# A change to a kernel

A Trainium2 kernel in raw Bass. Each change is traced through the code before it is run; then its result is given, and at the end why.

## The inputs

From the reference program:

~~~python
kernel_name = 'mk_conv_attn_hybrid_d2_conv_nchw128_622d8a'
~~~

The reference program's inputs, by name, type and shape:

~~~text
x: float32 [32, 128, 28, 28]
L0_conv_w_shift1: float32 [128, 128, 3, 3]
L0_conv_w_add1: float32 [128, 128, 3, 3]
L0_conv_bn1_gamma: float32 [128]
L0_conv_bn1_beta: float32 [128]
L0_conv_w_shift2: float32 [128, 128, 3, 3]
L0_conv_w_add2: float32 [128, 128, 3, 3]
L0_conv_bn2_gamma: float32 [128]
L0_conv_bn2_beta: float32 [128]
L1_attn_W: float32 [384, 128]
L1_attn_b: float32 [384]
L1_ffn_router_w: float32 [128, 8]
L1_ffn_router_b: float32 [8]
L1_ffn_expert_w: float32 [8, 128, 128]
L1_ffn_expert_b: float32 [8, 128]
~~~

## The kernel

This version passes the check below. Parts that the changes do not touch are left out, as marked.

~~~python
import numpy as np
import concourse.bass as bass
from concourse import mybir
from contextlib import ExitStack
F32 = mybir.dt.float32
U32 = mybir.dt.uint32
ALU = mybir.AluOpType
ACT = mybir.ActivationFunctionType
AX = mybir.AxisListType
C = 128
H = W = 28
HP, WP = H + 2, W + 2
# ... lines 13 to 23 left out
PER_GROUP = C // GROUPS
JS = 2
STEPS = PER_GROUP // JS
ACT_TAPS = 4
ACT_SLOTS, DVE_SLOTS = 5, 6
TILES = (
# ... lines 30 to 37 left out
def plan():
# ... lines 39 to 41 left out
    first, last = [len(TILES[0])] * JS, [0] * JS
    for q in range(len(TILES[0])):
        quad = []
        for g in range(GROUPS):
# ... lines 46 to 56 left out
            first[p], last[p] = min(first[p], q), max(last[p], q)
# ... lines 58 to 62 left out
    return quads, act, dve, first, last
# ... lines 64 to 75 left out
    before = []
# ... lines 77 to 86 left out
def adder_layer(nc, name, chunks, load_chunk, norm, w_shift, w_add, store, stats_out):
    ctx = ExitStack()
    with ctx:
        def sb(n, shape, dt=F32):
            return ctx.enter_context(nc.sbuf_tensor(f"{name}_{n}", shape, dt))
        def sem(n):
            return ctx.enter_context(nc.semaphore(f"{name}_{n}"))
# ... lines 94 to 112 left out
        psum = ctx.enter_context(nc.psum_tensor(f"{name}_psum", [C, 8, 512], F32))
        dist = psum[:, 0:BANKS, 0:BANK_PIX]
        piece_ps = psum[:, BANKS, 0:PIECE_PIX]
# ... lines 116 to 149 left out
        def over_chunks(eng, body):
            if chunks > 2:
                with eng.Fori(0, chunks // 2 - 1) as i:
# ... lines 153 to 156 left out
        def over_steps(eng, first, last, step):
            with eng.Fori(first, last) as jj:
# ... lines 159 to 161 left out
        def _(sp):
            sp.dma_start(wraw, w_shift).then_inc(weights_in, 16)
            sp.dma_start(wadd[:].rearrange("p g j t -> p (g j t)"), w_add).then_inc(weights_in, 16)
            sp.sem_inc(stored, 16 * store.dmas)
# ... lines 166 to 169 left out
            def chunk_io(c, parity, last_pair):
# ... lines 171 to 174 left out
                sp.sem_inc(passed, 1)
# ... lines 176 to 180 left out
        def _(pool):
# ... lines 182 to 192 left out
            def normalise(c):
                if norm is None:
                    return
                scale, shift = norm
                x = inner(xin)
                pool.wait_ge(input_in, 16 * LOADS * (c + 1))
                pool.sem_inc(passed, 1)
                pool.tensor_scalar(x, x, scale, shift, ALU.mult, ALU.add).then_inc(normed, 1)
                pool.wait_ge(normed, c * NORM_STEPS + 1)
                pool.sem_inc(passed, 1)
                pool.tensor_scalar(x, x, 0.0, None, ALU.max).then_inc(normed, 1)
            def stage(c, jj):
                for p in range(JS):
                    pool.wait_ge(quads_done, (c * STEPS + jj) * QUADS + LAST_QUAD[p] + 1)
                    pool.sem_inc(passed, 1)
# ... lines 208 to 213 left out
            def chunk_help(c, parity, more):
# ... lines 215 to 221 left out
                src = window(y[parity], ACT_TAPS)
                for n in range(BOX_STEPS):
                    if n:
                        pool.wait_ge(boxed, c * BOX_STEPS + n)
                        src = rows_of(box[:, :])
                    pool.tensor_tensor(rows_of(box[:, :]), src, window(y[parity], ACT_TAPS + 1 + n), ALU.add)\
# ... lines 228 to 231 left out
        def _(dve):
            dve.sem_inc(dve_kept, N_DVE_BANKS)
            dve.sem_inc(counted, BANKS)
# ... lines 235 to 242 left out
            link(dve.scalar_tensor_tensor(wbit, wpow, float(np.sqrt(np.float32(2))), wmag, ALU.mult, ALU.is_lt))
            link(dve.scalar_tensor_tensor(wpow, wbit, 1.0, wpow, ALU.add, ALU.mult))
            link(dve.scalar_tensor_tensor(wpow, wmag, THRESHOLD, wpow, ALU.is_ge, ALU.mult))
# ... lines 246 to 248 left out
            link(dve.tensor_tensor(wflat, wraw, wpow, ALU.add))
            link(dve.tensor_reduce(wsum_taps[:, :], wadd[:, :, :, ACT_TAPS:TAPS].rearrange("p g j t -> p (g j) t"),
                                   axis=AX.X, op=ALU.add))
            dve.wait_ge(wsum_done, 1)
            link(dve.tensor_copy(wsum[:, :], psum[:, BANKS, 0:1]))
# ... lines 254 to 258 left out
            def body(c, parity, more, jj):
                u = c * STEPS + jj
                sums = 0
                for t, (q, p, g, taps) in enumerate(DVE_PLAN):
# ... lines 263 to 268 left out
                    for tap in taps[1:]:
# ... lines 270 to 272 left out
                        ins = dve.scalar_tensor_tensor(tile, window(y[parity], tap), w_now[:, p, g, tap:tap + 1], tile,
                                                       ALU.max, ALU.add)
# ... lines 275 to 279 left out
            def chunk_work(c, parity, more):
                dve.wait_ge(piece_kept, BANKS + c * STEPS)
                dve.sem_inc(passed, 1)
                over_steps(dve, 0, STEPS, lambda jj: body(c, parity, more, jj))
                for b in range(1, BANKS, 2):
                    dve.wait_ge(sums_done, c * BANKS + b + 1)
                    dve.tensor_scalar(box[:, b * BANK_PIX:(b + 1) * BANK_PIX], dist[:, b, :], wsum[:, 0:1], None, ALU.add)\
# ... lines 287 to 296 left out
        def _(act):
            def body(c, parity, jj):
                u = c * STEPS + jj
                for t, (q, p, g, (tap,)) in enumerate(ACT_PLAN):
# ... lines 301 to 303 left out
                    act.activation(rows_of(act_ring[:, ACT_SLOT[t], :]), window(y[parity], tap), ACT.Abs,
                                   bias=w_now[:, p, g, tap:tap + 1], scale=-1.0).then_inc(act_tiles, 1)
            def chunk_work(c, parity, more):
                act.wait_ge(piece_kept, BANKS + c * STEPS)
                act.sem_inc(passed, 1)
                over_steps(act, 0, STEPS, lambda jj: body(c, parity, jj))
                for b in range(0, BANKS, 2):
                    act.wait_ge(sums_done, c * BANKS + b + 1)
                    act.activation(box[:, b * BANK_PIX:(b + 1) * BANK_PIX], dist[:, b, :], ACT.Identity,
                                   bias=wsum[:, 0:1], scale=1.0).then_inc(act_kept, 1)
            act.sem_inc(act_kept, N_ACT_BANKS)
# ... lines 315 to 318 left out
        def _(pe):
            pe.sem_inc(quads_done, QUADS)
            pe.wait_ge(cleared, 8)
            pe.wait_ge(wstep, 10)
            pe.matmul(psum[:, BANKS, 0:1], wsum_taps[:, :], ones[:, 0:1], start=True, stop=True).then_inc(wsum_done, 1)
            pe.wait_ge(wstep, 11)
            def piece(ps, row0, rows):
                for tap in range(TAPS):
                    last = pe.matmul(rows_of(ps), wq[:, tap, :], window(xin, tap, row0, rows),
                                     start=(tap == 0), stop=(tap == TAPS - 1))
                last.then_inc(piece_done, 1)
            def input_ready(c):
                if norm is None:
# ... lines 332 to 337 left out
            def body(c, parity, more, jj):
                u = c * STEPS + jj
                for q, quad in enumerate(QUAD_PLAN):
# ... lines 341 to 349 left out
                    for b in range(BANKS):
                        for g, (t, is_act, p) in enumerate(quad):
                            tile = act_ring[:, ACT_SLOT[t], :] if is_act else dve_ring[:, DVE_SLOT[t], :]
                            last = pe.matmul(dist[PER_GROUP * g:PER_GROUP * (g + 1), b, :],
# ... lines 354 to 356 left out
                    last.then_inc(quads_done, 1)
# ... lines 358 to 370 left out
                              stop=True, skip_group_check=True).then_inc(sums_done, 1)
            over_chunks(pe, chunk_work)
TOK = H * W
TT = 112
NT = TOK // TT
# ... lines 376 to 381 stand in the diff
DEN_EPS = 1e-6
def batch_norm_scale(nc, name, stats, gamma, beta, scale, shift):
    with (
        nc.sbuf_tensor(f"{name}_mv", [C, 2], F32) as mv,
        nc.sbuf_tensor(f"{name}_gb", [C, 2], F32) as gb,
        nc.sbuf_tensor(f"{name}_half", [C, 1], F32) as half,
        nc.sbuf_tensor(f"{name}_rstd", [C, 1], F32) as rstd,
        nc.semaphore(f"{name}_params_in") as params_in,
        nc.semaphore(f"{name}_mv_ready") as mv_ready,
        nc.semaphore(f"{name}_half_ready") as half_ready,
        nc.semaphore(f"{name}_rstd_ready") as rstd_ready,
        nc.semaphore(f"{name}_scaled") as scaled,
        nc.Block() as block,
    ):
# ... lines 396 to 400 left out
        def _(pool):
            pool.memset(half[:], -0.5).then_inc(half_ready, 1)
            pool.wait_ge(half_ready, 1)
            pool.wait_ge(mv_ready, 2)
            pool.tensor_tensor(rstd[:], mv[:, 1:2], half[:], ALU.pow).then_inc(rstd_ready, 1)
        @block.vector
        def _(dve):
            dve.bn_aggr(mv[:], stats[:].rearrange("p n s -> p (n s)")).then_inc(mv_ready, 1)
            dve.wait_ge(mv_ready, 1)
            dve.tensor_scalar(mv[:, 1:2], mv[:, 1:2], BN_EPS, None, ALU.add).then_inc(mv_ready, 1)
            dve.wait_ge(rstd_ready, 1)
            dve.wait_ge(params_in, 32)
            dve.tensor_tensor(scale, gb[:, 0:1], rstd[:], ALU.mult).then_inc(scaled, 1)
            dve.wait_ge(scaled, 1)
            dve.tensor_tensor(shift, mv[:, 0:1], scale, ALU.mult).then_inc(scaled, 1)
            dve.wait_ge(scaled, 2)
            dve.tensor_tensor(shift, gb[:, 1:2], shift, ALU.subtract).then_inc(scaled, 1)
def token_layer(nc, images, conv_image, x_image, scale, shift, wqkv, b_qkv, b_v, router_w, router_b,
                expert_w, expert_b, out_image):
    ctx = ExitStack()
    with ctx:
        def sb(n, shape, dt=F32):
            return ctx.enter_context(nc.sbuf_tensor(f"t_{n}", shape, dt))
        def sem(n):
            return ctx.enter_context(nc.semaphore(f"t_{n}"))
        ident = sb("ident", [C, C])
        causal = sb("causal", [TT, TT])
        minus_half = sb("minus_half", [TT, NT])
        rank = sb("rank", [TT, E])
# ... lines 430 to 435 stand in the diff
        w_expert = sb("w_expert", [C, E * C])
        bias_expert = sb("bias_expert", [NT * E, NT * C])
        conv_in = sb("conv_in", [C, TOK])
        x_in = sb("x_in", [C, TOK])
        pre = sb("pre", [C, TOK])
# ... lines 441 to 447 left out
        norm_a_ch = sb("norm_a_ch", [C, TOK])
        low = [sb(f"low_{s}", [C, TOK]) for s in "qk"]
# ... lines 450 to 452 left out
        v_tok = sb("v_tok", [TT, NT, V1])
# ... lines 454 to 457 left out
        t2 = sb("t2", [TT, NT, C])
# ... lines 459 to 463 left out
        norm_b_ch = sb("norm_b_ch", [C, TOK])
        prob = sb("prob", [TT, NT, E])
        work = sb("work", [TT, NT, E])
        mask1 = sb("mask1", [TT, NT, E])
        mask2 = sb("mask2", [TT, NT, E])
# ... lines 469 to 474 stand in the diff
        def by_channels(bank):
            return [(slice(0, SPLIT), psum[:, bank, 0:SPLIT]), (slice(SPLIT, TOK), psum[:, bank + 1, 0:TOK - SPLIT])]
        def ch_tile(bank, t):
            return psum[:, bank + t // PER_BANK, (t % PER_BANK) * TT:(t % PER_BANK + 1) * TT]
        def by_tokens(bank):
            return psum[0:TT, bank:bank + 2, :].rearrange("p b (t c) -> p (b t) c", c=C)[:, 0:NT, :]
        def tok_tile(bank, t):
            return psum[0:TT, bank + t // PER_BANK, (t % PER_BANK) * C:(t % PER_BANK + 1) * C]
        def score_tile(t):
            return psum[0:TT, t // PER_BANK, (t % PER_BANK) * TT:(t % PER_BANK + 1) * TT]
        def state_tile(t):
            return psum[:, 2 + t // O_BANK, (t % O_BANK) * V1:(t % O_BANK + 1) * V1]
        def o_tile(t):
            return psum[0:TT, t // O_BANK, (t % O_BANK) * V1:(t % O_BANK + 1) * V1]
        def cols(t):
            return slice(t * TT, (t + 1) * TT)
        T01, B23, EXPERTS, B67 = 0, 2, 4, 6
        logits_ps = psum[0:TT, B67, 0:NT * E].rearrange("p (t e) -> p t e", e=E)
        gate_ps = psum[0:NT * E, B67 + 1, 0:TT]
        consts_in = sem("consts_in")
        const_made = sem("const_made")
        const_sum = sem("const_sum")
        loaded = sem("loaded")
        pre_ready = sem("pre_ready")
# ... lines 499 to 507 left out
        qk_ps = sem("qk_ps")
        low_ready = sem("low_ready")
        exp_ready = sem("exp_ready")
        qk_ready = sem("qk_ready")
        v_ps = sem("v_ps")
        v_ready = sem("v_ready")
# ... lines 514 to 524 left out
        rstd_b_ready = sem("rstd_b_ready")
        norm_b_ready = sem("norm_b_ready")
        norm_b_ps = sem("norm_b_ps")
        norm_b_ch_ready = sem("norm_b_ch_ready")
        logits_made = sem("logits_made")
        gate_step = sem("gate_step")
# ... lines 531 to 550 stand in the diff
            def load(n):
                sp.dma_start(conv_in[:, :], conv_image(n)).then_inc(loaded, 16)
                sp.dma_start(x_in[:, :], x_image(n)).then_inc(loaded, 16)
            def keep(n):
                sp.wait_ge(out_ch_ready, n + 2)
                sp.dma_start(out_image(n), out_ch[:, :]).then_inc(out_stored, 16)
            sp.sem_inc(out_stored, 16)
            load(0)
            sp.dma_start(w_qkv[:].rearrange("p s c -> p (s c)"), wqkv).then_inc(consts_in, 16)
            sp.dma_start(bias_qk[:, :], b_qkv).then_inc(consts_in, 16)
            sp.dma_start(bias_v[:, :], b_v).then_inc(consts_in, 16)
            sp.dma_start(w_router[:, :], router_w).then_inc(consts_in, 16)
            sp.dma_start(bias_router[:, :], router_b).then_inc(consts_in, 16)
            sp.dma_start(w_expert[:, :], expert_w).then_inc(consts_in, 16)
            sp.wait_ge(const_made, 8)
            for t in range(NT):
# ... lines 567 to 577 stand in the diff
        CONSTS = 16 * (6 + NT)
        @block.gpsimd
        def _(pool):
            pool.memset(ident[:], 0.0).then_inc(const_made, 1)
            pool.memset(causal[:], 1.0).then_inc(const_made, 1)
            pool.memset(minus_half[:], -0.5).then_inc(const_made, 1)
            pool.memset(bias_expert[:], 0.0).then_inc(const_made, 1)
            pool.memset(v_tok[:, :, C:V1], 1.0).then_inc(const_made, 1)
            pool.memset(rank[:], 1.0).then_inc(const_made, 1)
            pool.wait_ge(const_made, 6)
            pool.affine_select(out=ident[:], in_=ident[:], compare_op=ALU.not_equal, fill=1.0, base=0,
# ... lines 589 to 591 left out
            for e in range(E - 1):
                pool.memset(rank[:, e:e + 1], float(E - e)).then_inc(const_made, 1)
            def rstd(n, stat, mv, var, var_made, out, ready):
                pool.wait_ge(stat, 2 * NT * (n + 1))
                pool.sem_inc(passed, 1)
                pool.tensor_scalar(var[:], mv[:, :, 1], LN_EPS, None, ALU.add).then_inc(var_made, 1)
                pool.wait_ge(var_made, n + 1)
                pool.tensor_tensor(out[:], var[:], minus_half[:], ALU.pow).then_inc(ready, 1)
            def rstd_of_a(n):
# ... lines 601 to 610 stand in the diff
                dve.wait_ge(loaded, 32 * (n + 1))
                dve.scalar_tensor_tensor(pre[:, :], conv_in[:, :], scale, x_in[:, :], ALU.mult, ALU.add)\
                    .then_inc(pre_ready, 1)
            def stats(n, src, st, mv, stat):
                for t in range(NT):
                    dve.bn_stats(st[:, t, :], src[:, t, :]).then_inc(stat, 1)
                for t in range(NT):
                    if t == 0:
                        dve.wait_ge(stat, 2 * NT * n + NT)
                        dve.sem_inc(passed, 1)
                    dve.bn_aggr(mv[:, t, :], st[:, t, :]).then_inc(stat, 1)
            def normalise(src, mv, rstd, out, ready):
                for t in range(NT):
                    last = dve.tensor_scalar(out[:, t, :], src[:, t, :], mv[:, t, 0:1], rstd[:, t:t + 1],
                                             ALU.subtract, ALU.mult)
                last.then_inc(ready, 1)
            def a_stats(n):
                dve.wait_ge(t_tok_ready, n + 1)
                stats(n, t_tok, st_a, mv_a, stat_a)
# ... lines 630 to 641 stand in the diff
                    for at, ps in by_channels(bank):
                        last = dve.scalar_tensor_tensor(qk[s][:, at], ps, bias_qk1[:, s:s + 1], low[s][:, at],
                                                        ALU.add, ALU.max)
# ... lines 645 to 651 stand in the diff
                dve.wait_ge(score_ps, n + 1)
                mask = causal[:, :].rearrange("p (o c) -> p o c", o=1)
                for t, k in ((0, PER_BANK), (PER_BANK, NT - PER_BANK)):
                    last = dve.tensor_tensor(score[:, t:t + k, :],
                                             psum[0:TT, t // PER_BANK, 0:k * TT].rearrange("p (t c) -> p t c", c=TT),
                                             mask.broadcast_to((TT, k, TT)), ALU.mult)
                last.then_inc(score_ready, 1)
            def a_state(n):
                dve.wait_ge(state_ps, n + 1)
                dve.tensor_copy(state[:, 1, :], state_tile(0)).then_inc(state_step, 1)
                for t in range(2, NT):
                    dve.wait_ge(state_step, (NT - 1) * n + t - 1)
                    dve.tensor_tensor(state[:, t, :], state_tile(t - 1), state[:, t - 1, :], ALU.add)\
                        .then_inc(state_step, 1)
            def a_out(n):
                dve.wait_ge(o_ps, n + 1)
                full = psum[0:TT, 0:2, 0:O_BANK * V1].rearrange("p b (t c) -> p b t c", c=V1)[:, :, :, C:V1]
                dve.tensor_scalar(den[:, 0:6].rearrange("p (b t o) -> p b t o", b=2, o=1), full, DEN_EPS, None, ALU.add)\
                    .then_inc(den_step, 1)
                dve.tensor_scalar(den[:, 6:7], o_tile(6)[:, C:V1], DEN_EPS, None, ALU.add).then_inc(den_step, 1)
                dve.wait_ge(den_step, 3 * n + 2)
                dve.reciprocal(rden[:, :], den[:, 0:NT]).then_inc(den_step, 1)
                dve.wait_ge(den_step, 3 * n + 3)
                for t in range(NT):
                    last = dve.scalar_tensor_tensor(t2[:, t, :], o_tile(t)[:, 0:C], rden[:, t:t + 1], t_tok[:, t, :],
                                                    ALU.mult, ALU.add)
                last.then_inc(t2_ready, 1)
            def b_stats(n):
                dve.wait_ge(t2_ready, n + 1)
                stats(n, t2, st_b, mv_b, stat_b)
            def b_norm(n):
                dve.wait_ge(rstd_b_ready, n + 1)
                normalise(t2, mv_b, rstd_b, norm_b, norm_b_ready)
            def b_router(n):
                at = [0]
                def step(ins):
                    at[0] += 1
                    ins.then_inc(gate_step, 1)
                    dve.wait_ge(gate_step, GATE_STEPS * n + at[0])
                def per_expert(x):
                    return x.rearrange("p (t o) -> p t o", o=1).broadcast_to((TT, NT, E))
                ranks = rank[:, :].rearrange("p (o e) -> p o e", o=1).broadcast_to((TT, NT, E))
                biases = bias_router[:, :].rearrange("p (o e) -> p o e", o=1).broadcast_to((TT, NT, E))
                some, first, second, total = (top[:, i, :] for i in range(4))
                def highest(out, x):
                    step(dve.tensor_reduce(out, x[:, :, :], axis=AX.X, op=ALU.max))
                dve.wait_ge(logits_made, n + 1)
                step(dve.tensor_tensor(prob[:, :, :], logits_ps, biases, ALU.add))
                highest(some, prob)
                step(dve.tensor_tensor(prob[:, :, :], prob[:, :, :], per_expert(some), ALU.subtract))
                dve.wait_ge(prob_exp, n + 1)
                step(dve.tensor_reduce(total, prob[:, :, :], axis=AX.X, op=ALU.add))
                step(dve.reciprocal(total, total))
                step(dve.tensor_tensor(prob[:, :, :], prob[:, :, :], per_expert(total), ALU.mult))
                for value, mask in ((first, mask1), (second, mask2)):
                    highest(value, prob)
                    step(dve.tensor_tensor(work[:, :, :], prob[:, :, :], per_expert(value), ALU.is_equal))
                    step(dve.tensor_tensor(work[:, :, :], work[:, :, :], ranks, ALU.mult))
                    highest(some, work)
                    step(dve.tensor_tensor(mask[:, :, :], work[:, :, :], per_expert(some), ALU.is_equal))
                    if mask is mask1:
                        step(dve.scalar_tensor_tensor(prob[:, :, :], mask[:, :, :], -2.0, prob[:, :, :], ALU.mult, ALU.add))
                step(dve.tensor_tensor(total, first, second, ALU.add))
                step(dve.reciprocal(total, total))
                step(dve.tensor_tensor(first, first, total, ALU.mult))
                step(dve.tensor_tensor(second, second, total, ALU.mult))
                step(dve.tensor_tensor(gate[:, :, :], mask1[:, :, :], per_expert(first), ALU.mult))
                step(dve.tensor_tensor(work[:, :, :], mask2[:, :, :], per_expert(second), ALU.mult))
# ... lines 720 to 777 stand in the diff
                act.wait_ge(pre_ready, n + 1)
                act.activation(t_ch[:, :], pre[:, :], ACT.Relu, bias=shift, scale=1.0).then_inc(t_ch_ready, 1)
            def a_t_tok(n):
                act.wait_ge(t_ps, n + 1)
                act.copy(t_tok[:, :, :], by_tokens(T01)).then_inc(t_tok_ready, 1)
            def keep_channels(out, bank, made, at_least, ready):
                act.wait_ge(made, at_least)
                for at, ps in by_channels(bank):
                    last = act.copy(out[:, at], ps)
                last.then_inc(ready, 1)
# ... lines 788 to 796 stand in the diff
            def b_norm(n):
                keep_channels(norm_b_ch, B67, norm_b_ps, n + 1, norm_b_ch_ready)
            def b_prob(n):
                act.wait_ge(gate_step, GATE_STEPS * n + 3)
                act.activation(prob[:, :, :], prob[:, :, :], ACT.Exp).then_inc(prob_exp, 1)
# ... lines 802 to 834 stand in the diff
                pe.wait_ge(ready, at_least)
                for t in range(NT):
                    last = pe.transpose(ch_tile(bank, t), src[:, t, :], ident[0:TT, 0:TT])
                last.then_inc(made, 1)
            def to_tokens(src, bank, made):
                for t in range(NT):
                    last = pe.transpose(tok_tile(bank, t), src[:, cols(t)], ident[:, :])
                last.then_inc(made, 1)
            def a_t(n):
                pe.wait_ge(t_ch_ready, n + 1)
                if not isinstance(n, int) or n > 0:
                    pe.wait_ge(t2_ready, n)
                to_tokens(t_ch, T01, t_ps)
            def a_norm(n):
                to_channels(norm_a, B23, norm_a_ready, n + 1, norm_a_ps)
            def a_qk(n):
                pe.wait_ge(norm_a_ch_ready, n + 1)
                for s, bank in ((0, T01), (1, B23)):
                    for at, ps in by_channels(bank):
# ... lines 854 to 871 stand in the diff
            def a_out(n):
                pe.wait_ge(score_ready, n + 1)
                pe.wait_ge(state_step, (NT - 1) * (n + 1))
                for t in range(NT):
                    last = pe.matmul(o_tile(t), score[:, t, :], v_tok[:, t, :], start=True, stop=(t == 0))
                    if t:
                        last = pe.matmul(o_tile(t), q_ch[:, cols(t)], state[:, t, :], start=False, stop=True)
                last.then_inc(o_ps, 1)
            def b_norm(n):
                pe.wait_ge(out_ch_ready, n + 1)
                to_channels(norm_b, B67, norm_b_ready, n + 1, norm_b_ps)
            def b_router(n):
                pe.wait_ge(norm_b_ch_ready, n + 1)
                for t in range(NT):
                    last = pe.matmul(logits_ps[:, t, :], norm_b_ch[:, cols(t)], w_router[:, :], start=True, stop=True)
                last.then_inc(logits_made, 1)
            def b_gates(n):
# ... lines 889 to 940 stand in the diff
        self.x = x
    def __call__(self, sp, xin, chunk, done):
        view = xin[:].rearrange("p (h n) w -> p h n w", n=IMGS)
        for n in range(IMGS):
            sp.dma_start(view[:, 1:1 + H, n, 1:1 + W],
# ... lines 946 to 968 left out
def build(nc, x, w_shift1, w_add1, gamma1, beta1, w_shift2, w_add2, gamma2, beta2, wqkv, b_qkv, b_v, router_w,
          router_b, expert_w, expert_b, out):
    images = x.shape[0]
    chunks = images // IMGS
    kept1 = nc.dram_tensor("kept1", (chunks, C, PIX), F32).ap()
    kept2 = nc.dram_tensor("kept2", (images, C, TOK), F32).ap()
    def image_of(t):
        return lambda n: t[bass.ds(n, 1)].rearrange("o c x -> (o c) x")
    with (
        nc.sbuf_tensor("stats1", [C, chunks * BANKS, 6], F32) as stats1,
        nc.sbuf_tensor("stats2", [C, chunks * BANKS, 6], F32) as stats2,
        nc.sbuf_tensor("bn1", [C, 2], F32) as bn1,
        nc.sbuf_tensor("bn2", [C, 2], F32) as bn2,
    ):
# ... lines 983 to 987 left out
        token_layer(nc, images, image_of(kept2), image_of(x.rearrange("n c h w -> n c (h w)")), bn2[:, 0:1],
                    bn2[:, 1:2], wqkv, b_qkv, b_v.broadcast_to((TT, C)), router_w, router_b.broadcast_to((TT, E)),
                    expert_w, expert_b, image_of(out.rearrange("n c h w -> n c (h w)")))
def kernel(x, L0_conv_w_shift1, L0_conv_w_add1, L0_conv_bn1_gamma, L0_conv_bn1_beta, L0_conv_w_shift2,
# ... lines 992 to 1001 left out
    arrays = {
# ... lines 1003 to 1009 left out
        "router_w": L1_ffn_router_w, "router_b": np.asarray(L1_ffn_router_b).reshape(1, E),
        "expert_w": np.asarray(L1_ffn_expert_w).transpose(1, 0, 2).reshape(C, E * C), "expert_b": L1_ffn_expert_b,
# ... lines 1012 to 1018 left out
~~~

## The check

Each version is built for the chip and then run in the instruction-level simulator with its race detector on. The run must end, and the outputs must be finite and agree with the reference within bounds. A version can fail by a data race, a semaphore race, a deadlock, NaN or inf, wrong values, a read of memory that it has not written, or a refusal by the build. The simulator fills memory that was never written with NaN and refuses most reads of bytes that still belong to an earlier tile.

## Change 1, to the kernel above

~~~diff
--- before.py
+++ after.py
@@ -376,6 +376,8 @@
 PER_BANK = 4
 SPLIT = PER_BANK * TT
 E = 8
+ACT_E = PER_BANK
+DVE_E = E - ACT_E
 V1 = C + 1
 O_BANK = 3
 LN_EPS = 1e-5
@@ -430,6 +432,7 @@
         w_qkv = sb("w_qkv", [C, 3, C])
         bias_qk = sb("bias_qk", [C, 3])
         bias_qk1 = sb("bias_qk1", [C, 3])
+        minus_bias = sb("minus_bias", [C, 3])
         bias_v = sb("bias_v", [TT, C])
         w_router = sb("w_router", [C, E])
         bias_router = sb("bias_router", [TT, E])
@@ -469,6 +472,7 @@
         top = sb("top", [TT, 4, NT])
         gate = sb("gate", [TT, NT, E])
         gate_t = sb("gate_t", [NT * E, TT])
+        scaled = sb("scaled", [TT, NT, ACT_E, C])
         t3 = sb("t3", [TT, NT, C])
         out_ch = sb("out_ch", [C, TOK])
         psum = ctx.enter_context(nc.psum_tensor("t_psum", [C, 8, 512], F32))
@@ -531,20 +535,26 @@
         prob_exp = sem("prob_exp")
         gate_t_made = sem("gate_t_made")
         gate_t_ready = sem("gate_t_ready")
-        bias_made = sem("bias_made")
         expert_made = sem("expert_made")
         acc_step = sem("acc_step")
+        scaled_ready = sem("scaled_ready")
         out_ps = sem("out_ps")
         out_ch_ready = sem("out_ch_ready")
         out_stored = sem("out_stored")
         passed = sem("passed")
         GATE_STEPS = 24
-        ACC_STEPS = NT * (E + 1)
-        def pipelined(eng, attention_first, both, experts_last):
-            attention_first(0)
-            with eng.Fori(0, images - 1) as i:
-                both(i + 1, i)
-            experts_last(images - 1)
+        ACC_STEPS = NT * DVE_E
+        def pipelined(eng, pre, phase1, phase2):
+            pre(0)
+            phase1(0, None)
+            phase2(0, None, 1)
+            phase1(1, 0)
+            with eng.Fori(0, images - 2) as i:
+                phase2(i + 1, i, i + 2)
+                phase1(i + 2, i + 1)
+            phase2(images - 1, images - 2, None)
+            phase1(None, images - 1)
+            phase2(None, images - 1, None)
         block = ctx.enter_context(nc.Block())
         @block.sync
         def _(sp):
@@ -567,11 +577,10 @@
                 sp.dma_start(bias_expert[t * E:(t + 1) * E, t * C:(t + 1) * C], expert_b).then_inc(consts_in, 16)
             sp.wait_ge(pre_ready, 1)
             load(1)
-            if images > 2:
-                with sp.Fori(0, images - 2) as i:
-                    sp.wait_ge(pre_ready, i + 2)
-                    load(i + 2)
-                    keep(i)
+            with sp.Fori(0, images - 2) as i:
+                sp.wait_ge(pre_ready, i + 2)
+                load(i + 2)
+                keep(i)
             keep(images - 2)
             keep(images - 1)
             sp.wait_ge(out_stored, 16 * (images + 1))
@@ -601,10 +610,16 @@
                 rstd(n, stat_a, mv_a, var_a, var_a_made, rstd_a, rstd_a_ready)
             def rstd_of_b(n):
                 rstd(n, stat_b, mv_b, var_b, var_b_made, rstd_b, rstd_b_ready)
-            def both(a, b):
-                rstd_of_b(b)
-                rstd_of_a(a)
-            pipelined(pool, rstd_of_a, both, rstd_of_b)
+            def pre(n):
+                pass
+            def phase1(c, a):
+                if a is not None:
+                    rstd_of_b(a)
+                if c is not None:
+                    rstd_of_a(c)
+            def phase2(a, b, c):
+                pass
+            pipelined(pool, pre, phase1, phase2)
         @block.vector
         def _(dve):
             def a_pre(n):
@@ -630,12 +645,6 @@
             def a_norm(n):
                 dve.wait_ge(rstd_a_ready, n + 1)
                 normalise(t_tok, mv_a, rstd_a, norm_a, norm_a_ready)
-            def a_low(n):
-                for s, bank in ((0, T01), (1, B23)):
-                    dve.wait_ge(qk_ps, 2 * n + s + 1)
-                    for at, ps in by_channels(bank):
-                        last = dve.tensor_scalar(low[s][:, at], ps, bias_qk[:, s:s + 1], 0.0, ALU.add, ALU.min)
-                    last.then_inc(low_ready, 1)
             def a_elu(n):
                 for s, bank in ((0, T01), (1, B23)):
                     dve.wait_ge(exp_ready, 2 * n + s + 1)
@@ -645,7 +654,7 @@
                     last.then_inc(qk_ready, 1)
             def a_v(n):
                 dve.wait_ge(v_ps, n + 1)
-                dve.tensor_tensor(v_tok[:, :, 0:C], by_tokens(T01),
+                dve.tensor_tensor(v_tok[:, :, 0:C], by_tokens(EXPERTS),
                                   bias_v[:, :].rearrange("p (o c) -> p o c", o=1).broadcast_to((TT, NT, C)), ALU.add)\
                     .then_inc(v_ready, 1)
             def a_scores(n):
@@ -720,58 +729,55 @@
                 step(dve.tensor_tensor(gate[:, :, :], gate[:, :, :], work[:, :, :], ALU.add))
                 assert at[0] == GATE_STEPS
             def b_tile(n, t):
-                for e in range(E):
-                    if e % PER_BANK == 0:
-                        dve.wait_ge(expert_made, 2 * NT * n + 2 * t + e // PER_BANK + 1)
-                    if e:
-                        dve.wait_ge(acc_step, ACC_STEPS * n + (E + 1) * (t + 1) + e)
-                    src = t3 if e else t2
+                for e in range(ACT_E, E):
+                    if e == ACT_E:
+                        dve.wait_ge(expert_made, 2 * NT * n + 2 * t + 2)
+                    if e > ACT_E:
+                        dve.wait_ge(acc_step, ACC_STEPS * n + DVE_E * (t + 1) + e - ACT_E)
+                    src = t3 if e > ACT_E else t2
                     dve.scalar_tensor_tensor(
-                        t3[:, t, :], psum[0:TT, EXPERTS + e // PER_BANK, (e % PER_BANK) * C:(e % PER_BANK + 1) * C],
+                        t3[:, t, :], psum[0:TT, EXPERTS + 1, (e - ACT_E) * C:(e - ACT_E + 1) * C],
                         gate[:, t, e:e + 1], src[:, t, :], ALU.mult, ALU.add).then_inc(acc_step, 1)
-                dve.wait_ge(acc_step, ACC_STEPS * n + (E + 1) * (t + 1) + E)
-                if t == 0:
-                    dve.wait_ge(bias_made, n + 1)
-                dve.tensor_tensor(t3[:, t, :], tok_tile(B67, t), t3[:, t, :], ALU.add).then_inc(acc_step, 1)
-            def attention(n):
-                a_pre(n)
-                a_stats(n)
-                a_norm(n)
-                a_low(n)
-                a_elu(n)
-                a_v(n)
-                a_scores(n)
-                a_state(n)
-                a_out(n)
-            def both(a, b):
-                a_pre(a)
-                b_stats(b)
-                a_stats(a)
-                b_norm(b)
-                a_norm(a)
-                b_router(b)
-                a_low(a)
-                b_tile(b, 0)
-                a_elu(a)
-                a_v(a)
-                b_tile(b, 1)
-                a_scores(a)
-                a_state(a)
-                for t in range(2, NT):
-                    b_tile(b, t)
-                a_out(a)
-            def experts(n):
-                b_stats(n)
-                b_norm(n)
-                b_router(n)
-                for t in range(NT):
-                    b_tile(n, t)
-            dve.sem_inc(acc_step, E + 1)
+            def phase1(c, a):
+                if a is not None:
+                    b_stats(a)
+                if c is not None:
+                    a_stats(c)
+                if a is not None:
+                    b_norm(a)
+                if c is not None:
+                    a_norm(c)
+                if a is not None:
+                    b_router(a)
+                if c is not None:
+                    a_v(c)
+                    a_elu(c)
+            def phase2(a, b, c):
+                if b is not None:
+                    b_tile(b, 0)
+                if a is not None:
+                    a_scores(a)
+                if b is not None:
+                    b_tile(b, 1)
+                if a is not None:
+                    a_state(a)
+                if b is not None:
+                    for t in range(2, 4):
+                        b_tile(b, t)
+                if c is not None:
+                    a_pre(c)
+                if b is not None:
+                    for t in range(4, NT):
+                        b_tile(b, t)
+                if a is not None:
+                    a_out(a)
+            dve.sem_inc(acc_step, DVE_E)
             dve.wait_ge(consts_in, CONSTS)
             dve.wait_ge(const_made, 8 + E - 1)
             dve.tensor_scalar(bias_qk1[:, :], bias_qk[:, :], 1.0, None, ALU.add).then_inc(const_sum, 1)
-            dve.wait_ge(const_sum, 1)
-            pipelined(dve, attention, both, experts)
+            dve.tensor_scalar(minus_bias[:, :], bias_qk[:, :], -1.0, None, ALU.mult).then_inc(const_sum, 1)
+            dve.wait_ge(const_sum, 2)
+            pipelined(dve, a_pre, phase1, phase2)
         @block.scalar
         def _(act):
             def a_relu(n):
@@ -788,9 +794,14 @@
             def a_norm(n):
                 keep_channels(norm_a_ch, B23, norm_a_ps, n + 1, norm_a_ch_ready)
             def a_exp(n):
+                for s, bank in ((0, T01), (1, B23)):
+                    act.wait_ge(qk_ps, 2 * n + s + 1)
+                    for at, ps in by_channels(bank):
+                        last = act.activation(low[s][:, at], ps, ACT.Relu, bias=minus_bias[:, s:s + 1], scale=-1.0)
+                    last.then_inc(low_ready, 1)
                 for s in range(2):
                     act.wait_ge(low_ready, 2 * n + s + 1)
-                    act.activation(low[s][:, :], low[s][:, :], ACT.Exp).then_inc(exp_ready, 1)
+                    act.activation(low[s][:, :], low[s][:, :], ACT.Exp, scale=-1.0).then_inc(exp_ready, 1)
             def a_k(n):
                 act.wait_ge(k_ps, n + 1)
                 act.copy(k_tok[:, :, :], by_tokens(B23)).then_inc(k_tok_ready, 1)
@@ -802,33 +813,47 @@
             def b_gate(n):
                 act.wait_ge(gate_t_made, n + 1)
                 act.copy(gate_t[:, :], gate_ps).then_inc(gate_t_ready, 1)
+            def b_tile(n, t):
+                act.wait_ge(expert_made, 2 * NT * n + 2 * t + 1)
+                for e in range(ACT_E):
+                    last = act.activation(scaled[:, t, e, :], psum[0:TT, EXPERTS, e * C:(e + 1) * C], ACT.Identity, bias=0.0,
+                                          scale=gate[:, t, e:e + 1])
+                last.then_inc(scaled_ready, 1)
             def b_out(n):
                 act.wait_ge(out_stored, 16 * (n + 1))
                 keep_channels(out_ch, B67, out_ps, n + 1, out_ch_ready)
-            def attention(n):
-                a_relu(n)
-                a_t_tok(n)
-                a_norm(n)
-                a_exp(n)
-                a_k(n)
-            def both(a, b):
-                a_relu(a)
-                a_t_tok(a)
-                b_norm(b)
-                a_norm(a)
-                b_prob(b)
-                b_gate(b)
-                a_exp(a)
-                a_k(a)
-                b_out(b)
-            def experts(n):
-                b_norm(n)
-                b_prob(n)
-                b_gate(n)
-                b_out(n)
+            def phase1(c, a):
+                if c is not None:
+                    a_t_tok(c)
+                if a is not None:
+                    b_norm(a)
+                if c is not None:
+                    a_norm(c)
+                if a is not None:
+                    b_prob(a)
+                if c is not None:
+                    a_exp(c)
+                if a is not None:
+                    b_gate(a)
+            def phase2(a, b, c):
+                if b is not None:
+                    b_tile(b, 0)
+                if a is not None:
+                    a_k(a)
+                if b is not None:
+                    for t in range(1, 4):
+                        b_tile(b, t)
+                if c is not None:
+                    a_relu(c)
+                if b is not None:
+                    for t in range(4, NT):
+                        b_tile(b, t)
+                    b_out(b)
             act.sem_inc(out_ch_ready, 1)
+            act.sem_inc(scaled_ready, 1)
+            act.wait_ge(const_sum, 2)
             act.preload_act_table(ACT.Exp)
-            pipelined(act, attention, both, experts)
+            pipelined(act, a_relu, phase1, phase2)
         @block.tensor
         def _(pe):
             def to_channels(src, bank, ready, at_least, made):
@@ -854,18 +879,19 @@
                         last = pe.matmul(ps, w_qkv[:, s, :], norm_a_ch[:, at], start=True, stop=True)
                     last.then_inc(qk_ps, 1)
             def a_v(n):
-                pe.wait_ge(qk_ready, 2 * n + 1)
                 for t in range(NT):
-                    last = pe.matmul(tok_tile(T01, t), norm_a_ch[:, cols(t)], w_qkv[:, 2, :], start=True, stop=True)
+                    last = pe.matmul(tok_tile(EXPERTS, t), norm_a_ch[:, cols(t)], w_qkv[:, 2, :], start=True, stop=True)
                 last.then_inc(v_ps, 1)
+            def a_k(n):
                 pe.wait_ge(qk_ready, 2 * n + 2)
                 to_tokens(k_ch, B23, k_ps)
             def a_scores(n):
-                pe.wait_ge(v_ready, n + 1)
                 for t in range(NT):
                     last = pe.matmul(score_tile(t), k_ch[:, cols(t)], q_ch[:, cols(t)], start=True, stop=True)
                 last.then_inc(score_ps, 1)
+            def a_state(n):
                 pe.wait_ge(k_tok_ready, n + 1)
+                pe.wait_ge(v_ready, n + 1)
                 for t in range(NT - 1):
                     last = pe.matmul(state_tile(t), k_tok[:, t, :], v_tok[:, t, :], start=True, stop=True)
                 last.then_inc(state_ps, 1)
@@ -889,52 +915,68 @@
                 pe.wait_ge(gate_step, GATE_STEPS * (n + 1))
                 pe.sem_inc(passed, 1)
                 pe.transpose(gate_ps, gate[:, :, :].rearrange("p t e -> p (t e)"), ident[0:TT, 0:TT]).then_inc(gate_t_made, 1)
-                pe.wait_ge(gate_t_ready, n + 1)
-                for b, k in ((0, PER_BANK), (1, NT - PER_BANK)):
-                    last = pe.matmul(psum[0:TT, B67 + b, 0:k * C], gate_t[:, :],
-                                     bias_expert[:, b * PER_BANK * C:(b * PER_BANK + k) * C], start=True, stop=True)
-                last.then_inc(bias_made, 1)
             def b_experts(n, t):
                 for half in range(2):
-                    pe.wait_ge(acc_step, ACC_STEPS * n + (E + 1) * t + PER_BANK * (half + 1))
+                    if half == 0:
+                        pe.wait_ge(scaled_ready, NT * n + t + 1)
+                    else:
+                        pe.wait_ge(acc_step, ACC_STEPS * n + DVE_E * (t + 1))
                     pe.matmul(psum[0:TT, EXPERTS + half, :], norm_b_ch[:, cols(t)],
-                              w_expert[:, half * PER_BANK * C:(half + 1) * PER_BANK * C], start=True, stop=True)                        .then_inc(expert_made, 1)
-            def b_out(n):
-                to_channels(t3, B67, acc_step, ACC_STEPS * (n + 1) + E + 1, out_ps)
-            def attention(n):
-                a_t(n)
-                a_norm(n)
-                a_qk(n)
-                a_v(n)
-                a_scores(n)
-                a_out(n)
-            def both(a, b):
-                a_t(a)
-                b_norm(b)
-                a_norm(a)
-                b_router(b)
-                a_qk(a)
-                b_gates(b)
-                b_experts(b, 0)
-                a_v(a)
-                b_experts(b, 1)
-                a_scores(a)
-                b_experts(b, 2)
-                b_experts(b, 3)
-                a_out(a)
-                for t in range(4, NT):
-                    b_experts(b, t)
-                b_out(b)
-            def experts(n):
-                b_norm(n)
-                b_router(n)
-                b_gates(n)
-                for t in range(NT):
-                    b_experts(n, t)
-                b_out(n)
+                              w_expert[:, half * PER_BANK * C:(half + 1) * PER_BANK * C], start=True, stop=True)\
+                        .then_inc(expert_made, 1)
+            def b_sum(n, t):
+                if t == 0:
+                    pe.wait_ge(gate_t_ready, n + 1)
+                pe.matmul(ch_tile(B67, t), bias_expert[:, t * C:(t + 1) * C], gate_t[:, :], start=True, stop=False)
+                pe.wait_ge(scaled_ready, NT * n + t + 2)
+                for e in range(ACT_E):
+                    pe.matmul(ch_tile(B67, t), scaled[:, t, e, :], ident[0:TT, 0:TT], start=False, stop=False)
+                pe.wait_ge(acc_step, ACC_STEPS * n + DVE_E * (t + 2))
+                last = pe.matmul(ch_tile(B67, t), t3[:, t, :], ident[0:TT, 0:TT], start=False, stop=True)
+                if t == NT - 1:
+                    last.then_inc(out_ps, 1)
+            def pre(n):
+                pass
+            def phase1(c, a):
+                if c is not None:
+                    a_t(c)
+                if a is not None:
+                    b_norm(a)
+                if c is not None:
+                    a_norm(c)
+                if a is not None:
+                    b_router(a)
+                if c is not None:
+                    a_qk(c)
+                    a_v(c)
+                if a is not None:
+                    b_gates(a)
+            def phase2(a, b, c):
+                if a is not None:
+                    pe.wait_ge(v_ready, a + 1)
+                if b is not None:
+                    b_experts(b, 0)
+                if a is not None:
+                    a_k(a)
+                    a_scores(a)
+                if b is not None:
+                    b_experts(b, 1)
+                if a is not None:
+                    a_state(a)
+                if b is not None:
+                    b_sum(b, 0)
+                    b_experts(b, 2)
+                    b_sum(b, 1)
+                if a is not None:
+                    a_out(a)
+                if b is not None:
+                    for t in range(3, NT):
+                        b_experts(b, t)
+                        b_sum(b, t - 1)
+                    b_sum(b, NT - 1)
             pe.wait_ge(consts_in, CONSTS)
             pe.wait_ge(const_made, 8 + E - 1)
-            pipelined(pe, attention, both, experts)
+            pipelined(pe, pre, phase1, phase2)
 class ImageLoads:
     dmas = IMGS
     def __init__(self, x):
~~~

### Trace

1. The hunks, in order.
- Constants ACT_E = 4 and DVE_E = 4.
- SBUF `minus_bias` [C,3].
- SBUF `scaled` [TT,NT,4,C], 7*4*128*4 = 14336 bytes per partition.
- Semaphores: `bias_made` out, `scaled_ready` in. ACC_STEPS goes from 63 to 28. `pipelined` becomes pre/phase1/phase2.
- SP: the `if images > 2` goes.
- Pool: `rstd_of_b` and `rstd_of_a` move into phase1.
- DVE: `a_low` goes, `a_v` reads banks 4-5, `b_tile` covers e = 4..7 from bank 5, new order, `minus_bias` is made.
- ACT: `a_exp` does Relu(-x-b), then Exp with scale -1. New `b_tile` reads bank 4 into `scaled`.
- PE: `a_v` to banks 4-5, `a_k` and `a_state` split out, bias matmul moved, `b_sum` accumulates in banks 6-7.

2. Loop coverage. Phase1 calls are (0,None), (1,0), (i+2,i+1) for i = 0..images-3, ending at (images-1,images-2), then (None,images-1). Phase2 calls are (0,None,1), (i+1,i,i+2), (images-1,images-2,None), (None,images-1,None). Each image gets one a-half, one b-half and one pre (0, 1, then i+2). All four compute engines share the helper, so the counts agree.

3. Arithmetic of `low`. Relu with scale -1 and bias -b gives max(-(x+b),0) = -min(x+b,0), and Exp with scale -1 gives exp(min(x+b,0)). The DVE then takes max(x+b+1, that), as before. Is `minus_bias` written before use? ACT runs `act.wait_ge(const_sum, 2)`, and both DVE producers increment it. Closed.

4. Could ACT's Relu meet DVE's elu in a bank? Relu s=0 reads banks 0-1 and s=1 reads 2-3. DVE waits `exp_ready` 2n+1, and the Exp for s=0 sits behind both Relus in ACT's strict FIFO. Even if the Relu for s=1 were still running, DVE would be in banks 0-1. For s=1 DVE needs the second Exp, which waits `low_ready` 2n+2. PE may write banks 2-3 while ACT reads 0-1: different banks. Reuse of `low` for n+1 needs `qk_ps` of n+1, which PE gives after `pe.wait_ge(qk_ready, 2 * n + 2)`. No conflict.

5. Banks 4-5, shared by v and the experts. PE `a_v(c)` in phase1 follows `b_sum(n, 6)`, which waited `scaled_ready` 7n+8 and `acc_step` 28n+32. The initial values are 1 and 4, so those are ACT's and DVE's last tile. For c=1 the previous user is v of image 0, closed by `pe.wait_ge(v_ready, a + 1)` with a=0. `b_experts(b,0)` after `a_v(a)` sits behind the same wait. The final phase2 has a=None and no wait, but phase1(None, last) writes no v. The bank pair is handed over each time.

6. Expert counts, n=0. Half 0: t=0 waits `scaled_ready` 1, the initial increment; t=1 waits 2, ACT tile 0; t=6 waits 7, tile 5. Half 1: t=0 waits `acc_step` 4, t=1 waits 8, t=6 waits 28, tile 5. For n=1, t=0 they are 8 and 32, all of image 0. ACT waits `expert_made` 14n+2t+1 and DVE 14n+2t+2: bank 4 and bank 5. DVE e=5 waits 4(t+1)+1, the e=4 write of the same `t3`. Each half's write follows its own reader.

7. Banks 6-7. `b_gates` transposes into bank 7 after all 24 gate steps, so the logits in bank 6 are read and `norm_b` is evacuated (`norm_b_ch_ready`). `b_sum(n,0)` waits `gate_t_ready` n+1, so ACT has left bank 7. Does `start=True` on tile t spoil tile t-1? The Trainium skill's PSUM page says it clears bits over the 2 KiB bank but no data; tile t-1's group has stopped, since each `b_sum` is one uninterrupted group on PE. Interleaved `b_experts` use other banks. Within a group nothing else touches 6-7, so the four scaled matmuls and the t3 matmul add. ACT reads only after `out_ps`; the next `b_norm(a)` waits `out_ch_ready` a+1, which is b_out(a-1) with the initial increment. Holds.

8. Values and shapes in `b_sum`. `bias_expert[:, t*C:(t+1)*C]` is [56,128] with only rows t*8..t*8+7 nonzero, and `gate_t` [56,112], giving [128,112]. `scaled[:, t, e, :]` and `t3[:, t, :]` are [112,128] against ident [112,112], giving their transposes. The sum is t2 plus eight gated experts plus bias, already by channel. `by_channels` splits at 448 = 4*112, matching `ch_tile`. Fp32 output, 112 columns, legal.

9. ACT `b_tile` reads `gate` as scale [112,1]. Who orders it after DVE? ACT's `b_gate` waits `gate_t_made`, which PE gives after `gate_step` 24(n+1). Overwriting `gate` for n+1 needs `logits_made` n+2, behind PE's full `scaled_ready` wait. `scaled` and `t3` of n+1 are written after `expert_made` of n+1, issued after image n's `b_sum` matmuls; the skill's TensorE page says matmuls complete in program order. Identity reading PSUM into fp32 SBUF is legal on ScalarE.

10. Attention banks. `a_k(a)` waits `qk_ready` 2a+2: both elus have read banks 0-3. `a_scores` reuses banks 0-1; is its dropped `v_ready` needed? v no longer lives there, and `a_state` waits it before reading `v_tok`. `a_state` writes banks 2-3 after `k_tok_ready`. `a_out` waits `score_ready` and 6(n+1) of `state_step`. `a_t(c)` waits `t2_ready` c, DVE's last read of banks 0-1 and of `t_tok`. Closed.

11. Other reuse. `t2(b)` is read by `b_tile(b, 0..6)` before `a_out(a)` overwrites it on DVE, and step 5's accumulation waits show those reads done. `pre(c+1)` follows `a_stats(c)`, which waits `t_tok_ready`, after ACT's relu(c). `t_ch(c)` is rewritten after ACT waited `t_ps` of c-1. `norm_b_ch` is rewritten only after `norm_b_ps`, behind the experts. One correction: the accumulation waits meant are those of step 6.

12. Deadlock in phase1. PE: a_t, b_norm, a_norm, b_router, a_qk, a_v, b_gates. DVE: b_stats, a_stats, b_norm, a_norm, b_router, a_v, a_elu. ACT: a_t_tok, b_norm, a_norm, b_prob, a_exp, b_gate. DVE's router needs logits and ACT's b_prob, both before a_qk. `a_v` on DVE needs only PE. `b_gates` needs the router, done before DVE's a_v. No cycle. Pool's b-then-a order matches DVE's stats order.

13. Deadlock in phase2. PE experts 0; k and scores; experts 1; state; sum 0; experts 2; sum 1; a_out; experts 3. DVE tile 0, scores, tile 1, a_state, tiles 2 and 3. PE's a_out needs a_state, which precedes tile 2 on DVE; tile 3 needs experts 3, after a_out, whose waits are already met. ACT: tile 0, a_k, tiles 1-3, relu(c), which needs a_pre(c). DVE reaches a_pre after tile 3, and PE meanwhile waits on nothing later. a_pre(c) needs load(c): SP needs `pre_ready` c, and before it keep(c-3), which waits for b_out(c-3) from the previous phase2. First case, load(2): needs pre_ready 2 only. No cycle.

14. Space: growth is 14336+12 bytes. The full total cannot be formed with declarations left out; the visible image tensors are about 3-3.6 KB each, so a few dozen stay well below 208 KiB.

15. Forecast. No fault is found. The riskiest new access is PE's `a_v` into the expert banks, closed by `b_sum(b, NT - 1)`'s two waits and `pe.wait_ge(v_ready, a + 1)`; next is the accumulation in banks 6-7, closed by one group at a time. The version should pass.

Verdict before the run: it passes the check (chance of passing: 90 in 100).

### Result

The version passed the check.

## Why change 1 passed

A near version failed with a data race:

~~~text
PsumBankConflict: PSUM bank conflict (core 0): Activation READ(t_psum) and the earlier DVE READ(t_psum) both use PSUM bank 4, partitions 0-31, and nothing orders them: the earlier instruction is DVE instruction #10790 and engine Activation is only synchronized with DVE instructions through #10785.
[cut]
~~~

From that version to this one:

~~~diff
--- before.py
+++ after.py
@@ -377,7 +377,6 @@
 SPLIT = PER_BANK * TT
 E = 8
-ACT_E = 3
+ACT_E = PER_BANK
 DVE_E = E - ACT_E
-DVE_AT = (PER_BANK - ACT_E, DVE_E)
 V1 = C + 1
 O_BANK = 3
@@ -732,11 +731,11 @@
             def b_tile(n, t):
                 for e in range(ACT_E, E):
-                    if e == ACT_E or e % PER_BANK == 0:
-                        dve.wait_ge(expert_made, 2 * NT * n + 2 * t + e // PER_BANK + 1)
+                    if e == ACT_E:
+                        dve.wait_ge(expert_made, 2 * NT * n + 2 * t + 2)
                     if e > ACT_E:
                         dve.wait_ge(acc_step, ACC_STEPS * n + DVE_E * (t + 1) + e - ACT_E)
                     src = t3 if e > ACT_E else t2
                     dve.scalar_tensor_tensor(
-                        t3[:, t, :], psum[0:TT, EXPERTS + e // PER_BANK, (e % PER_BANK) * C:(e % PER_BANK + 1) * C],
+                        t3[:, t, :], psum[0:TT, EXPERTS + 1, (e - ACT_E) * C:(e - ACT_E + 1) * C],
                         gate[:, t, e:e + 1], src[:, t, :], ALU.mult, ALU.add).then_inc(acc_step, 1)
             def phase1(c, a):
@@ -818,5 +817,5 @@
                 act.wait_ge(expert_made, 2 * NT * n + 2 * t + 1)
                 for e in range(ACT_E):
-                    last = act.activation(scaled[:, t, e, :], psum[0:TT, EXPERTS, e * C:(e + 1) * C], ACT.Copy,
+                    last = act.activation(scaled[:, t, e, :], psum[0:TT, EXPERTS, e * C:(e + 1) * C], ACT.Identity, bias=0.0,
                                           scale=gate[:, t, e:e + 1])
                 last.then_inc(scaled_ready, 1)
@@ -921,6 +920,6 @@
                     if half == 0:
                         pe.wait_ge(scaled_ready, NT * n + t + 1)
-                    if DVE_AT[half]:
-                        pe.wait_ge(acc_step, ACC_STEPS * n + DVE_E * t + DVE_AT[half])
+                    else:
+                        pe.wait_ge(acc_step, ACC_STEPS * n + DVE_E * (t + 1))
                     pe.matmul(psum[0:TT, EXPERTS + half, :], norm_b_ch[:, cols(t)],
                               w_expert[:, half * PER_BANK * C:(half + 1) * PER_BANK * C], start=True, stop=True)\
~~~

The place that could most easily have broken is the expert result, which two engines now read. In this version `ACT_E = PER_BANK` puts that split exactly on a bank boundary. ACT reads `psum[0:TT, EXPERTS, e * C:(e + 1) * C]`, bank 4, for e = 0..3; DVE reads `psum[0:TT, EXPERTS + 1, ...]`, bank 5, for e = 4..7. The refill follows the same line: PE's half 0 waits `scaled_ready`, half 1 waits `acc_step`.

The near version had `ACT_E = 3`. Expert 3 was in bank 4, so DVE took its last quarter while ACT read the first three, both released by the same `expert_made` value, 2·NT·n + 2t + 1. PE's half 0 waited for both readers before refilling, but nothing ordered one reader against the other. The message names exactly that kind of pair: Activation READ and DVE READ, bank 4, partitions 0-31. It does not name the tile, so the source lines are likely `b_tile` on each engine; DVE's other printed reader of bank 4, `a_v`, is separated by PE's `v_ready` wait.

The message supplies the rule, two reads included. The Trainium skill's PSUM page states the same for the chip: reads against reads in one bank and quadrant raise `PSUM_COLLISION`, even at disjoint columns. The near version on a chip: not run.

The trace in hindsight. The forecast was right. Step 6 decided it: "bank 4 and bank 5", with "Each half's write follows its own reader"; recounted, tile 0 of image 1 waits 8 and 32, and half 1 at t=6 waits 28. Step 4 applied the reader-against-reader question to banks 0-3, but step 6 left it unsaid for banks 4-5, and step 15 ranked `a_v` as riskiest instead. Step 14 rests on left-out declarations, with "a few dozen" a guess; the successful build settles the space doubt. The run also settles the deadlock doubts of steps 12 and 13 for the tested image count.

To carry over. When work on one PSUM result is split between ScalarE and VectorE, check that each engine's reads lie in separate banks or quadrants, or that a wait orders the two readers; a wait on the next writer for both does not order them with each other.
